# A change to a kernel

A Trainium2 kernel in raw Bass. Each change is traced through the code before it is run; then its result is given, and at the end why.

## The inputs

From the reference program:

~~~python
kernel_name = 'mk_perceiver_d2_seqx_r4_4dc64f'
~~~

The reference program's inputs, by name, type and shape:

~~~text
x: float32 [16, 64, 256]
ctx_1024: float32 [16, 1601, 256]
L0_xattn_Wq: float32 [256, 256]
L0_xattn_bq: float32 [256]
L0_xattn_Wk: float32 [256, 256]
L0_xattn_bk: float32 [256]
L0_xattn_Wv: float32 [256, 256]
L0_xattn_bv: float32 [256]
L0_attn_in_proj_w: float32 [1024, 256]
L0_attn_in_proj_b: float32 [1024]
L0_attn_conv_w: float32 [512, 1, 4]
L0_attn_conv_b: float32 [512]
L0_attn_x_proj_w: float32 [48, 512]
L0_attn_dt_proj_w: float32 [512, 16]
L0_attn_dt_proj_b: float32 [512]
L0_attn_A_log: float32 [512, 16]
L0_attn_D_param: float32 [512]
L0_attn_out_proj_w: float32 [256, 512]
L0_attn_out_proj_b: float32 [256]
L0_ffn_W_fc: float32 [1024, 256]
L0_ffn_W_proj: float32 [256, 1024]
L1_xattn_Wq: float32 [256, 256]
L1_xattn_bq: float32 [256]
L1_xattn_Wk: float32 [256, 256]
L1_xattn_bk: float32 [256]
L1_xattn_Wv: float32 [256, 256]
L1_xattn_bv: float32 [256]
L1_xattn_Wo: float32 [256, 256]
L1_xattn_bo: float32 [256]
L1_attn_Wq: float32 [256, 256]
L1_attn_bq: float32 [256]
L1_attn_Wk: float32 [256, 256]
L1_attn_bk: float32 [256]
L1_attn_Wv: float32 [256, 256]
L1_attn_bv: float32 [256]
L1_attn_Wo: float32 [256, 256]
L1_attn_bo: float32 [256]
L1_attn_Wtq: float32 [2, 256]
L1_attn_btq: float32 [2]
L1_attn_Wfq: float32 [256, 2]
L1_attn_bfq: float32 [256]
L1_ffn_gate_w: float32 [256, 8]
L1_ffn_gate_b: float32 [8]
L1_ffn_w1: float32 [8, 256, 256]
L1_ffn_b1: float32 [8, 256]
L1_ffn_w2: float32 [8, 256, 256]
L1_ffn_b2: float32 [8, 256]
~~~

## The kernel

This version passes the check below. Parts that the changes do not touch are left out, as marked.

~~~python
from contextlib import ExitStack
import numpy as np
import concourse.bass as bass
from concourse import mybir
F32 = mybir.dt.float32
F32R = mybir.dt.float32r
BF16 = mybir.dt.bfloat16
U32 = mybir.dt.uint32
ALU = mybir.AluOpType
ACT = mybir.ActivationFunctionType
AX = mybir.AxisListType
P = 128
B, L, D = 16, 64, 256
LK = 1601
TOK = B * L
TILES = TOK // P
KD = D // P
HALF = 512
# ... lines 19 to 28 left out
H, DH = 16, 16
# ... lines 30 to 44 left out
    def sb(name, shape, dt=F32):
        return ctx.enter_context(nc.sbuf_tensor(name, shape, dt))
    def ps(name, shape=(P, HALF), dt=F32):
        return ctx.enter_context(nc.psum_tensor(name, list(shape), dt))
    def sem(name):
        return ctx.enter_context(nc.semaphore(name))
# ... lines 51 to 54 left out
def rowvec(k, name):
    return k.rows[:, ROWV[name], :]
# ... lines 57 to 65 left out
def load_rest(e, k, i, r):
    for rows in (slice(0, 64), slice(64, REST)):
        e.dma_start(k.cR[r][rows, :, :], k.ctx[2 * i:2 * i + 2, MAIN + rows.start:MAIN + rows.stop, :].rearrange("b p d -> p b d")
# ... lines 69 to 83 left out
def cross_attention(nc, k, first_loads, columns, constants, loads):
    scale = 1.0 / float(D) ** 0.5
    with ExitStack() as ctx:
        sb, ps, sem = tools(nc, ctx)
# ... lines 88 to 93 left out
        qkT = sb("qkT", [P, KD, TOK])
# ... lines 95 to 103 left out
        on = sb("on", [P, D])
        onT = sb("onT", [P, KD, P])
        S = ps("S", [P, 4 * HALF])
# ... lines 107 to 352 left out
        def _(e):
            def keep_turned():
                e.wait_ge(s_fold, 1)
                e.activation(wqT[:, :, 0:D], O[:, :].rearrange("p (c n) -> p c n", c=KD), ACT.Copy).then_inc(s_fs, 1)
            def keep_bias():
                e.wait_ge(s_fold, 2)
                e.activation(qcol, tps[1][:, 0:KD], ACT.Copy).then_inc(s_fs, 1)
            def keep_fold():
                e.wait_ge(s_fold, 3)
                e.activation(wqk[:, :, :], tps[0][:, :].rearrange("p (c n) -> p c n", c=KD), ACT.Copy).then_inc(s_fs, 1)
# ... lines 363 to 377 left out
            def move_normed(n):
                e.wait_ge(s_tn, n + 1)
                src = (bank[0], bank[1], tps[0][:, :], tps[1][:, :])[n]
                e.activation(k.xT[:, :, 2 * n * P:(2 * n + 2) * P].rearrange("p c (u n) -> p c u n", u=2),
                             src.rearrange("p (u c n) -> p c u n", u=2, c=KD), ACT.Copy).then_inc(s_xT, 1)
# ... lines 383 to 386 left out
            def move_first(g, src):
                a, u = GROUPS[g][0] * P, len(GROUPS[g])
                e.wait_ge(s_t0, g + 1)
                e.activation(k.xT[:, :, a:a + u * P].rearrange("p c (u n) -> p c u n", u=u),
                             src.rearrange("p (u c n) -> p c u n", u=u, c=KD), ACT.Copy).then_inc(s_e0, 1)
# ... lines 392 to 412 left out
            for i in range(1, TILES + 2):
                if i >= 2:
# ... lines 415 to 417 left out
                    e.activation(onT[:, :, :], X[:, 0:D].rearrange("p (c n) -> p c n", c=KD), ACT.Copy
# ... lines 419 to 437 left out
        def _(e):
# ... lines 439 to 486 left out
            def evacuate(i, g):
# ... lines 488 to 491 left out
                rows = n_keys(c0)
                e.tensor_copy(pT[0:rows, c0:c0 + n, :],
                              tps[g % 2][0:rows, 0:n * P].rearrange("p (c n) -> p c n", n=P)).then_inc(s_te, 1)
# ... lines 495 to 578 left out
def load_states(e, m, g):
    h = UNITS[2 * g // DS][0]
    n = 2 * g % DS
    rows = m.b_dram[h, n:n + 2, :].rearrange("n t -> (n t)")
    e.dma_start(m.bs[g % SLOTS][:, :, :].rearrange("p n t -> p (n t)"),
                rows.unsqueeze(0).to_broadcast([P, 2 * HALF])).then_inc(m.s_bs[g % SLOTS], 16)
def mamba(nc, k, m, loads):
    with ExitStack() as ctx:
        sb, ps, sem = tools(nc, ctx)
# ... lines 588 to 592 left out
        S = [k.xn[:, 4:8, :].rearrange("p t d -> p (t d)")] + [k.w_in[:, i, :] for i in range(2)]
# ... lines 594 to 596 left out
        T = ps("T", [P, 2 * HALF])
# ... lines 598 to 664 left out
        def _(e):
            loads(e)
            for h in range(2):
# ... lines 668 to 671 left out
                e.dma_start(m.b_dram[h], m.rows[B_AT:B_AT + DS, h * HALF:(h + 1) * HALF]).then_inc(s_bd, 16)
# ... lines 673 to 721 left out
        def _(e):
# ... lines 723 to 746 left out
            def keep_rows(h):
                e.wait_ge(s_fp, pe_at["xj", h])
                e.activation(m.rows[:, h * HALF:(h + 1) * HALF], xq[h], ACT.Copy).then_inc(s_fa, 1)
# ... lines 750 to 819 left out
            def weigh(s, b):
# ... lines 821 to 823 left out
                for q in (2 * b, 2 * b + 1):
                    if q < 3 or not on_dve(s):
                        i = e.activation(weighed[s % 2][:, q * Q:(q + 1) * Q], T[:, q * Q:(q + 1) * Q], ACT.Copy,
# ... lines 827 to 829 left out
            e.activation(qT, Y[:, 0:HALF], ACT.Copy).then_inc(s_wt, 1)
            e.wait_ge(s_fp, pe_at["wT", 1])
            e.activation(kTb[:, :, 0:D], Y[:, HALF:2 * HALF].rearrange("p (c n) -> p c n", c=KD), ACT.Copy).then_inc(s_wt, 1)
            e.wait_ge(s_fp, pe_at["vo", 0])
            e.activation(vT, T[:, HALF:2 * HALF], ACT.Copy).then_inc(s_vo, 1)
# ... lines 835 to 838 left out
            e.activation(k.w5[0][:, :, :], qk[:, :, 0:D], ACT.Copy)
            e.activation(k.w5v[:, :, D + 2], qk[:, :, D], ACT.Copy)
            e.activation(k.bq5[:, :], Y[:, qk_at:qk_at + KD], ACT.Copy)
            e.activation(k.btq[:, 2:3], Y[:, qk_at + KD:qk_at + KD + 1], ACT.Copy).then_inc(s_qt, 1)
            e.wait_ge(s_fp, pe_at["vo", 1])
            e.activation(k.wfq[0:1, :], spare[0:1, 0:D], ACT.Copy)
            e.activation(k.w5v[:, :, 0:D], T[:, HALF:2 * HALF].rearrange("p (c n) -> p c n", c=KD), ACT.Copy).then_inc(s_vo, 1)
# ... lines 846 to 864 left out
        def _(e):
# ... lines 866 to 880 left out
            def keep_rows():
                e.wait_ge(s_fp, pe_at["xj", 1])
                e.tensor_copy(m.rows[:, HALF:2 * HALF], xq[1]).then_inc(s_xe, 1)
# ... lines 884 to 980 left out
        def _(e):
# ... lines 982 to 1038 left out
            def dt_proj(h):
# ... lines 1040 to 1045 left out
                for c in range(CH):
                    at = slice(2 * DS * c, 2 * DS * c + DTR)
                    i = e.matmul(dq[c], k.w_dt[at, :], m.rows[at, h * HALF:(h + 1) * HALF], start=True, stop=True)
# ... lines 1049 to 1063 left out
            e.wait_ge(k.s_w5, k.n_w5)
# ... lines 1065 to 1072 left out
            for t in range(TILES):
                i = e.transpose(T[:, t * 2 * DS:(t + 1) * 2 * DS], m.rows[32:64, t * P:(t + 1) * P], k.ident[32:64, 32:64])
# ... lines 1075 to 1135 left out
SPAN = 32
HC = H * SPAN // P
LEAD = 3
def ffn_and_heads(nc, k):
    beta, thr, spikes = 0.9, 1.0, 5
    scale = float(DH) ** -0.5
    with ExitStack() as ctx:
        sb, ps, sem = tools(nc, ctx)
# ... lines 1144 to 1173 left out
        on = sb("hon", [P, D])
# ... lines 1175 to 1179 left out
        S = k.banks
        T = [ps(f"hT{i}") for i in range(2)]
# ... lines 1182 to 1229 left out
        pe_steps = [("out", 2), ("t2", 0), ("t2", 1), *fc(0), ("t2", 2), ("out", 3), ("cb", 0), ("pr", 0), ("kp", 0),
                    ("cb", 1), *fc(1), ("t2", 3), ("vp", 0), ("pr", 1), *fc(2), ("t3", 0), ("kp", 1), ("pr", 2), *fc(3), ("t3", 1),
                    ("pr", 3), ("vp", 1), ("t3", 2), ("kp", 2), ("vp", 2), ("kp", 3), ("vp", 3), ("t3", 3),
                    ("qp",), ("row",), ("qk", 0), ("sum",), ("reT",), ("sumsq",), ("qk", 1), ("pf", 0), ("pf", 1)]
        ac_steps = [("r2", 1), ("x2", 0), ("x2", 1), ("r2", 2), *sq(0), ("x2", 2), ("cv", 0), ("r2", 3), ("y", 0),
                    *sq(1), ("r3", 0), ("x2", 3), ("v", 0), ("y", 1), *sq(2), ("x3", 0), ("r3", 1), ("y", 2), *sq(3), ("x3", 1),
                    ("r3", 2), ("y", 3), ("v", 1), ("x3", 2), ("v", 2), ("v", 3), ("r3", 3), ("x3", 3),
                    ("nrm",), ("qk", 0), ("reT",), ("qk", 1), ("std",)]
# ... lines 1238 to 1259 left out
        def _(e):
# ... lines 1261 to 1371 left out
            def scores(t, part):
# ... lines 1373 to 1380 left out
                for c in range(HC):
                    for j in (part, part + 2):
                        rows, h = slice(j * SPAN, j * SPAN + DH), j * HC + c
                        for b in range(2):
                            i = e.matmul(S[t % 2][64 * b:64 * b + 64, h * L:(h + 1) * L], qT[t % 4][rows, c, 64 * b:64 * b + 64],
                                         kT[t % 4][rows, c, 64 * b:64 * b + 64], start=part == 0 and c == 0, stop=False,
# ... lines 1387 to 1475 left out
            def phases(g):
                e.wait_ge(k.s_w5, k.n_w5)
# ... lines 1478 to 1492 left out
            def turn_phases():
# ... lines 1494 to 1497 left out
                done(j, "reT")
            def project_turned(g):
                ac("reT")
                for u in range(2):
                    t = 2 * g + u
                    j = e.matmul((ROW, QK[0])[g][:, u * D:(u + 1) * D], k.reT[:, t * P:(t + 1) * P], k.wfq[:, :],
# ... lines 1504 to 1576 left out
        def _(e):
# ... lines 1578 to 1584 left out
            def move_turned2(q):
                pe("t2", q)
                done(e.activation(k.xT[:, :, 2 * q * P:(2 * q + 2) * P].rearrange("p c (u n) -> p c u n", u=2),
                                  normed[q][:, :].rearrange("p (u c n) -> p c u n", u=2, c=KD), ACT.Copy), "x2", q)
# ... lines 1589 to 1599 left out
            def move_y(q):
# ... lines 1601 to 1603 left out
                done(e.activation(y[q % 2][:, :], yp[q % 2], ACT.Copy), "y", q)
            def move_values(p):
# ... lines 1606 to 1608 left out
                done(e.activation(k.vx[:, 2 * p:2 * p + 2, :, 0:DH], T[0][:, :].rearrange("p (u h d) -> p u h d", u=2, d=DH),
                                  ACT.Copy), "v", p)
# ... lines 1611 to 1614 left out
            def move_normed3(q):
                pe("t3", q)
                done(e.activation(k.xT[:, :, 2 * q * P:(2 * q + 2) * P].rearrange("p c (u n) -> p c u n", u=2),
                                  T[0][:, :].rearrange("p (u c n) -> p c u n", u=2, c=KD), ACT.Copy), "x3", q)
            def move_turned(t, g):
# ... lines 1620 to 1622 left out
                e.activation(pT[:, 4 * g:4 * g + 4, :], T[0][:, :].rearrange("p (u n) -> p u n", n=P), ACT.Copy
                             ).then_inc(s_te, 1)
            def move_out(t):
# ... lines 1626 to 1628 left out
                e.activation(onT[:, :, :], T[1][:, 0:D].rearrange("p (c n) -> p c n", c=KD), ACT.Copy).then_inc(s_oe, 1)
            def move_rotated(t, part):
# ... lines 1631 to 1634 left out
                e.activation(dst[:, :, :], T[1][:, :].rearrange("p (c n) -> p c n", n=P), ACT.Copy
# ... lines 1636 to 1643 left out
            def move_normed(n):
                e.wait_ge(s_tx, n + 1)
                e.activation(k.xT[:, :, 2 * n * P:(2 * n + 2) * P].rearrange("p c (u n) -> p c u n", u=2),
                             (O if n == 3 else T[1])[:, :].rearrange("p (u c n) -> p c u n", u=2, c=KD), ACT.Copy
# ... lines 1648 to 1652 left out
                    root(0)
                if tile(i - 2):
                    move_out(i - 2)
                if tile(i - 1):
                    move_turned(i - 1, 1)
                if tile(i + 2):
                    move_rotated(i + 2, 0)
                if i == 2:
                    root3(3)
                if tile(i):
                    exponentials(i)
                if tile(i + 2):
                    move_rotated(i + 2, 1)
                if i in (1, 5):
                    e.activation(warm[:, :], k.ident[:, 0:1], ACT.Sqrt)
                if i in (6, 7):
                    move_normed(i - 6)
            def move_phase(m):
                pe("qk", m)
                done(e.activation(k.w_in[:, m, 0:HALF], QK[m], ACT.Identity, bias=k.bq5[:, m:m + 1]), "qk", m)
            root2(1)
            move_turned2(0)
            move_turned2(1)
            root2(2)
            squares(0)
            move_turned2(2)
            pe("cb", 0)
            done(e.activation(bvT[:, :, :], X[:, 0:D].rearrange("p (c n) -> p c n", c=KD), ACT.Copy), "cv", 0)
            root2(3)
            move_y(0)
            squares(1)
            root3(0)
            move_turned2(3)
            move_values(0)
            move_y(1)
            squares(2)
            move_normed3(0)
            root3(1)
            move_y(2)
            squares(3)
            move_rotated(0, 0)
            move_normed3(1)
            root3(2)
            move_y(3)
            move_rotated(0, 1)
            move_rotated(1, 0)
            move_values(1)
            move_rotated(1, 1)
            move_normed3(2)
            step(0)
            move_values(2)
            move_values(3)
            step(1)
            step(2)
            move_normed3(3)
            for i in range(3, TILES + 1):
                step(i)
            ve("nrm2")
            done(e.activation(k.nrm[:, 1, first], k.nrm[:, 0, first], ACT.Sqrt), "nrm")
# ... lines 1712 to 1718 stand in the diff
            done(e.activation(std, var, ACT.Sqrt), "std")
            move_normed(2)
# ... lines 1721 to 1726 stand in the diff
            for r in range(2):
                e.memset(rot[r][:, :, DH:SPAN], 0.0).then_inc(s_z, 1)
            e.wait_ge(s_fp, pe_at["out", 3])
            for r in range(2):
                e.memset(v2[r][:, :, :, :, :], 0.0).then_inc(s_z, 1)
            hd = DH // 2
            sn = [k.trig[:, 1, i * hd:(i + 1) * hd].unsqueeze(1).to_broadcast([P, 2 * H, hd]) for i in range(2)]
            e.wait_ge(k.s_w4, k.n_w4)
            cs = k.trig[:, 0, :].unsqueeze(1).to_broadcast([P, 2 * H, DH])
            def turn_pairs(t):
                e.wait_ge(s_b, t + 1)
                e.wait_ge(s_fv, ve_at["k", t // 2])
                if t >= LEAD:
                    e.wait_ge(s_v2, t - LEAD + 1)
                if t >= 2:
                    e.wait_ge(s_rt, t - 1)
                e.tensor_tensor(t1[t % 2][:, :, :], k.qkb[:, t, :, :], cs, ALU.mult)
                e.tensor_tensor(t2[t % 2][:, :, 0:hd], k.qkb[:, t, :, hd:DH], sn[0], ALU.mult)
                e.tensor_tensor(t2[t % 2][:, :, hd:DH], k.qkb[:, t, :, 0:hd], sn[1], ALU.mult).then_inc(s_sn, 1)
            def spread_values(t):
                e.wait_ge(s_sn, min(t + LEAD, TILES))
                e.wait_ge(k.s_vs[t // 2 % 2], 32 * (t // 4 + 1))
                if t >= 2:
                    e.wait_ge(s_pv, t - 1)
                for u in range(2):
                    rows = slice(64 * u, 64 * u + 64)
                    for b in range(2):
                        src = (k.vx if b == u else k.vs)[rows, t, :, :].rearrange("p (h w) d -> p h w d", w=2)
                        j = e.tensor_copy(v2[t % 2][rows, :, b, u, :], src[:, :, u, :])
                j.then_inc(s_v2, 1)
            for t in range(LEAD):
                turn_pairs(t)
            for t in range(TILES):
                spread_values(t)
                if tile(t + LEAD):
                    turn_pairs(t + LEAD)
        @block.vector
        def _(e):
            bias = rowvec(k, "bq4").rearrange("p (h d) -> p h d", d=DH)
            e.wait_ge(k.s_w4, k.n_w4)
            pe = lambda *name: e.wait_ge(s_fp, pe_at[name])
            ac = lambda *name: e.wait_ge(s_fa, ac_at[name])
            own = lambda *name: e.wait_ge(s_fv, ve_at[name])
            def done(ins, *name):
                mark(ins, ve_at, "ve", s_fv, *name)
            def residual2(g):
                if g > 1:
                    pe("out", g)
                x = k.x[:, 2 * g:2 * g + 2, :].rearrange("p t d -> p (t d)")
                done(e.tensor_tensor(x, x, fp[1] if g == 1 else normed[g][:, :], ALU.add), "rs", g)
                own("rs", g)
                for t in (2 * g, 2 * g + 1):
                    j = tile_stats(e, k, t)
                done(j, "st2", g)
            def deviations2(q):
                ts = slice(2 * q, 2 * q + 2)
                own("st2", q)
                for t in (2 * q, 2 * q + 1):
                    j = e.bn_aggr(mv2[:, t, :], k.stats[:, t, :])
# ... lines 1786 to 2053 left out
def phase_and_experts(nc, k, out):
    scale = 1.0 / float(D) ** 0.5
    n_pairs = float(L * L)
    with ExitStack() as ctx:
        sb, ps, sem = tools(nc, ctx)
# ... lines 2059 to 2077 left out
        reT = k.reT
# ... lines 2079 to 2089 left out
        BK = [ps(f"BK{i}") for i in range(8)]
        HB, OB = BK[0:2], BK[2:4]
# ... lines 2092 to 2094 left out
        RE = 4
# ... lines 2096 to 2130 left out
        pe_steps = [("scores", 0), ("v", 0, 0), ("pT", 0), ("v", 0, 1), ("pv", 0, 0), ("pv", 0, 1), ("qk", 0), ("qp",),
                    ("qk", 1), ("row",), ("v", 1, 0), ("sum",), ("v", 1, 1), ("sumsq",), ("scores", 1), ("reT",),
                    ("pT", 1), ("pf", 0), ("pf", 1), ("pv", 1, 0), ("pv", 1, 1)]
        ac_steps = [("exp0", 0), ("exp", 0), ("v", 0, 0), ("pT", 0), ("v", 0, 1), ("qk", 0), ("qk", 1), ("nrm",),
                    ("v", 1, 0), ("v", 1, 1), ("std",), ("reT",), ("exp0", 1), ("exp", 1), ("pT", 1)]
# ... lines 2136 to 2167 left out
        def _(e):
# ... lines 2169 to 2171 left out
            def phases(g):
                ve("masked", 0)
                for t in (HT + 2 * g, HT + 2 * g + 1):
                    for c in range(KD):
                        i = e.matmul(BK[SUMS][:, 3 * t:3 * t + 3], k.xT[:, c, t * P:(t + 1) * P], k.w5v[:, c, D:D + 3],
# ... lines 2177 to 2179 left out
            def project(m):
                for c in range(KD):
                    i = e.matmul(BK[QK[m]][:, :], k.w5[0][:, c, m * P:(m + 1) * P], k.xT[:, c, HALF:TOK], start=c == 0, stop=c == 1)
                done(i, "qk", m)
            def spread_rows():
                ve("diag")
                done(e.matmul(BK[ROW][:, :], k.same_batch[:, :], diag.rearrange("p g t n -> p (g t n)"), start=True, stop=True),
                     "row")
            def batch_sum():
                ve("rowsum")
                done(e.matmul(BK[SUMS][:, 64:64 + HT], k.same_batch[:, :], rowsum[:, half(1)], start=True, stop=True), "sum")
            def batch_squares():
                ve("rowsq")
                done(e.matmul(BK[SUMS][:, 128:128 + HT], k.same_batch[:, :], rowsq[:, half(1)], start=True, stop=True), "sumsq")
            def scores(h):
                if h:
                    ac("v", 1, 1)
                for u, t in enumerate(tiles_of(h)):
                    for c in range(KD):
                        for b in range(2):
                            q = slice(t * P + 64 * b, t * P + 64 * b + 64)
                            i = e.matmul(BK[SC[h]][64 * b:64 * b + 64, u * L:(u + 1) * L], qT[:, c, q],
# ... lines 2202 to 2204 left out
            def turn_phases():
                ve("re")
                ac("v", 1, 0)
                for u, t in enumerate(tiles_of(1)):
                    i = e.transpose(BK[RE][0:5, u * P:(u + 1) * P], re[:, t, :], k.ident[:, :])
                done(i, "reT")
            def values(h, g, parts=(0, 1)):
                if h:
                    ac("qk", g)
                for u in parts:
                    t = HT * h + 2 * g + u
                    for c in range(KD):
                        i = e.matmul(BK[VB[h][g]][:, u * D:(u + 1) * D], k.xT[:, c, t * P:(t + 1) * P], k.w5v[:, c, 0:D],
# ... lines 2218 to 2220 left out
            def project_phase(g):
                ac("reT")
                if g:
                    ve("var")
                for u in range(2):
                    t = HT + 2 * g + u
                    i = e.matmul(BK[PF[g]][:, u * D:(u + 1) * D], reT[:, t * P:(t + 1) * P], k.wfq[:, :], start=True, stop=True)
                done(i, "pf", g)
            def turn(h):
# ... lines 2230 to 2232 left out
                for u, t in enumerate(tiles_of(h)):
                    i = e.transpose(BK[PT[h]][:, u * P:(u + 1) * P], pb[:, t, :], k.ident[:, :])
                done(i, "pT", h)
            def weigh(h, g):
# ... lines 2237 to 2240 left out
                for u in range(2):
                    t = HT * h + 2 * g + u
                    i = e.matmul(BK[PV[h][g]][:, u * D:(u + 1) * D], pT[:, t, :], v[:, t, :], start=True, stop=True)
                done(i, "pv", h, g)
            def turn_normed(h, g):
                e.wait_ge(s_xn, HT * h + 2 * g + 2)
                for u in range(2):
                    for c in range(KD):
                        i = e.transpose(BK[XN[h][g]][:, (2 * u + c) * P:(2 * u + c + 1) * P],
                                        k.xn[:, HT * h + 2 * g + u, c * P:(c + 1) * P], k.ident[:, :])
                i.then_inc(s_tp, 1)
            def scores_of_experts(h, g):
# ... lines 2253 to 2256 left out
                for u in (2 * g, 2 * g + 1):
                    t = HT * h + u
                    for c in range(KD):
                        i = e.matmul(BK[GATE[h]][:, u * E:(u + 1) * E], k.xT[:, c, t * P:(t + 1) * P], k.wg[:, c, :],
# ... lines 2261 to 2291 left out
            def turn_shares(h):
# ... lines 2293 to 2297 left out
                for u, t in enumerate(tiles_of(h)):
                    i = e.transpose(BK[CB[h]][0:E, u * P:(u + 1) * P], comb[:, t, :], k.ident[:, :])
                i.then_inc(s_cp, 1)
            def first_shares(h, g):
# ... lines 2302 to 2306 left out
                for u in range(2):
                    i = e.matmul(BK[SH[h][g]][:, u * D:(u + 1) * D], combT[h][:, (2 * g + u) * P:(2 * g + u + 1) * P],
# ... lines 2309 to 2347 left out
            values(1, 1, [1])
            first_shares(0, 1)
            batch_squares()
            output(0)
            scores(1)
            hidden(2)
            turn_phases()
            output(1)
            hidden(3)
            turn(1)
            project_phase(0)
            output(2)
            project_phase(1)
            hidden(4)
            weigh(1, 0)
            weigh(1, 1)
            output(3)
            hidden(5)
            output(4)
            hidden(6)
            output(5)
            turn_normed(1, 0)
            turn_normed(1, 1)
            hidden(7)
            scores_of_experts(1, 0)
            output(6, [0])
            scores_of_experts(1, 1)
            output(6, [1])
            hidden(8)
            turn_shares(1)
            output(7)
            first_shares(1, 0)
            hidden(9)
            first_shares(1, 1)
            for n in range(8, 2 * E):
                output(n)
                if n + 2 < 2 * E:
                    hidden(n + 2)
        @block.scalar
        def _(e):
            done = lambda ins, *name: mark(ins, ac_at, "ac", s_ac, *name)
            pe = lambda *name: e.wait_ge(s_pe, pe_at[name])
            ve = lambda *name: e.wait_ge(s_ve, ve_at[name])
            def large(j):
                e.wait_ge(k.s_w[j % SLOTS_W], 16 * (j // SLOTS_W + 1))
                e.activation(k.w_hi[j // 2][:, j % 2, :, :], k.raw[j % SLOTS_W][:, :, :], ACT.Copy).then_inc(s_hi, 1)
            def move(m):
                pe("qk", m)
                done(e.activation(qT[:, m, HALF:TOK], BK[QK[m]][:, :], ACT.Identity, bias=k.bq5[:, m:m + 1]), "qk", m)
            def move_values(h, g):
                pe("v", h, g)
                t = HT * h + 2 * g
                done(e.activation(flat(v[:, t:t + 2, :]), BK[VB[h][g]][:, :], ACT.Copy), "v", h, g)
            def norms():
                ve("nrm2")
                done(e.activation(nrm[:, 1, half(1)], nrm[:, 0, half(1)], ACT.Sqrt), "nrm")
            def spread():
                ve("var")
# ... lines 2406 to 2412 stand in the diff
                for b in range(2):
                    rows = slice(64 * b, 64 * b + 64)
                    done(e.activation(pb[rows, half(h), 64 * b:64 * b + 64], sm[rows, half(h), :], ACT.Exp, scale=scale),
                         ("exp0", "exp")[b], h)
            def move_probabilities(h):
                pe("pT", h)
                done(e.activation(pT[:, half(h), :], BK[PT[h]][:, :].rearrange("p (t n) -> p t n", n=P), ACT.Copy), "pT", h)
            def move_normed(h):
                for part in ("hi", "all"):
                    for g in range(2):
                        e.wait_ge(s_tp, 2 * h + g + 1)
                        t = HT * h + 2 * g
                        dst = (k.x_hi if part == "hi" else k.xT)[:, :, t * P:(t + 2) * P]
                        e.activation(dst.rearrange("p c (u n) -> p c u n", u=2),
                                     BK[XN[h][g]][:, :].rearrange("p (u c n) -> p c u n", u=2, c=KD), ACT.Copy).then_inc(s_xh, 1)
            def root(h):
                e.wait_ge(s_ln, 3 * h + 2)
                e.activation(sd[:, half(h)], veps[:, half(h)], ACT.Sqrt).then_inc(s_sd, 1)
            def rectify(n):
                h, x = divmod(n, E)
                for m in range(KD):
                    e.wait_ge(s_h, 2 * n + m + 1)
                    if n >= 1:
                        e.wait_ge(s_l, 2 * (n - 1) + m + 1)
                    if n >= 2:
                        e.wait_ge(s_o, 2 * n)
                    for dst in (hid[m][:, :], h_hi[n % 2][:, m, :]):
                        i = e.activation(dst, HB[m][:, :], ACT.Relu, bias=col(k, "b1", 2 * x + m))
                    i.then_inc(s_r, 1)
            def shares_across(h):
                e.wait_ge(s_cp, h + 1)
                e.activation(combT[h], BK[CB[h]][0:E, :], ACT.Copy).then_inc(s_ct, 1)
            e.activation(warm[:, :], k.ident[:, 0:1], ACT.Exp)
            exponentials(0)
            move_values(0, 0)
            move_probabilities(0)
            move_values(0, 1)
            e.activation(warm[:, :], k.ident[:, 0:1], ACT.Sqrt)
            large(0)
            large(1)
            large(2)
            large(3)
            root(0)
            move(0)
            move_normed(0)
            move(1)
            norms()
            rectify(0)
            large(4)
            rectify(1)
            move_values(1, 0)
            shares_across(0)
            move_values(1, 1)
            large(5)
            large(6)
            large(7)
            spread()
            move_phases()
            rectify(2)
            exponentials(1)
            large(8)
            rectify(3)
            move_probabilities(1)
            large(9)
            large(10)
            rectify(4)
            large(11)
            rectify(5)
            large(12)
            large(13)
            root(1)
            rectify(6)
            large(14)
            move_normed(1)
            large(15)
            rectify(7)
            rectify(8)
            shares_across(1)
            for n in range(9, 2 * E):
# ... lines 2492 to 2497 stand in the diff
                e.wait_ge(s_hi, j + 1)
                e.tensor_tensor(k.w_lo[j // 2][:, j % 2, :, :], k.raw[j % SLOTS_W][:, :, :],
                                k.w_hi[j // 2][:, j % 2, :, :].bitcast(F32), ALU.subtract).then_inc(s_lp, 1)
        @block.vector
        def _(e):
            pe = lambda *name: e.wait_ge(s_pe, pe_at[name])
            ac = lambda *name: e.wait_ge(s_ac, ac_at[name])
            def done(ins, *name):
                mark(ins, ve_at, "ve", s_ve, *name)
            def chain(ins, *name):
                done(ins, *name)
                e.wait_ge(s_ve, ve_at[name])
            def small_part(j):
                e.wait_ge(s_hi, j + 1)
                e.tensor_tensor(k.w_lo[j // 2][:, j % 2, :, :], k.raw[j % SLOTS_W][:, :, :],
                                k.w_hi[j // 2][:, j % 2, :, :].bitcast(F32), ALU.subtract).then_inc(s_lo, 1)
            wide = lambda a: a.unsqueeze(2).to_broadcast([P, HT, L])
            def phases():
                hs = half(1)
                pe("qp")
                chain(e.tensor_tensor(qp[:, hs, :], BK[SUMS][:, 3 * HT:6 * HT].rearrange("p (t g) -> p t g", g=3),
                                      k.btq[:, :].unsqueeze(1).to_broadcast([P, HT, 3]), ALU.add), "qp")
                chain(e.tensor_tensor(qsq[:, hs, :], qp[:, hs, 0:2], qp[:, hs, 0:2], ALU.mult), "qsq")
                done(e.tensor_tensor(nrm[:, 0, hs], qsq[:, hs, 0], qsq[:, hs, 1], ALU.add), "nrm2")
                for g in range(2):
                    i = e.tensor_tensor(diag[:, g], wide(qp[:, hs, g]),
                                        k.diag64[:, :].unsqueeze(1).to_broadcast([P, HT, L]), ALU.mult)
                done(i, "diag")
            def distances():
                hs = half(1)
                pe("row")
                for g in range(2):
                    i = e.tensor_tensor(dd[:, g], wide(qp[:, hs, g]),
                                        BK[ROW][:, g * HT * L:(g + 1) * HT * L].rearrange("p (t n) -> p t n", n=L), ALU.subtract)
                chain(i, "dd")
                chain(e.tensor_tensor(dq, dd, dd, ALU.mult), "dq")
                chain(e.tensor_tensor(dist[:, hs, :], dq[:, 0], dq[:, 1], ALU.add), "dist")
                done(e.reduce_sum(rowsum[:, hs], dist[:, hs, :], AX.X), "rowsum")
            def spreads():
                hs = half(1)
                ac("nrm")
                chain(e.tensor_scalar(nrm[:, 0, hs], nrm[:, 1, hs], 1e-12, None, ALU.max), "nrmx")
                chain(e.reciprocal(nrm[:, 1, hs], nrm[:, 0, hs]), "nri")
                done(e.scalar_tensor_tensor(re[:, hs, 1:3], qp[:, hs, 0:2], 0.1,
                                            nrm[:, 1, hs].unsqueeze(2).to_broadcast([P, HT, 2]), ALU.mult, ALU.mult), "re")
                pe("sum")
                chain(e.tensor_scalar(mean[:, hs], BK[SUMS][:, 64:64 + HT], 1.0 / n_pairs, None, ALU.mult), "mean")
                chain(e.tensor_tensor(dev[:, hs, :], dist[:, hs, :], wide(mean[:, hs]), ALU.subtract), "dev")
                chain(e.tensor_tensor(dev[:, hs, :], dev[:, hs, :], dev[:, hs, :], ALU.mult), "devsq")
                done(e.reduce_sum(rowsq[:, hs], dev[:, hs, :], AX.X), "rowsq")
            def masks():
                hs = half(1)
                o, a = ok[1][:, :, :], ady[:, :, :]
                chain(e.tensor_scalar(a, dd[:, 1], -4096.0, None, ALU.mult), "ady0")
                chain(e.scalar_tensor_tensor(a, dd[:, 1], 4096.0, a, ALU.mult, ALU.max), "ady")
                pe("sumsq")
                e.wait_ge(s_ve, ve_at["rowsq",])
                done(e.tensor_scalar(var[:, hs], BK[SUMS][:, 128:128 + HT], 1.0 / (n_pairs - 1.0), None, ALU.mult), "var")
                chain(e.scalar_tensor_tensor(o, dd[:, 0], -1.0, a, ALU.mult, ALU.is_le), "ok")
# ... lines 2557 to 2568 left out
            def shift(h):
                hs = half(h)
                pe("scores", h)
                for u, t in enumerate(tiles_of(h)):
                    i = e.scalar_tensor_tensor(sm[:, t, :], BK[SC[h]][:, u * L:(u + 1) * L], qp[:, t, 2:3], ok[h][:, u, :],
# ... lines 2574 to 2580 left out
            def denominators(h):
                ac("exp", h)
                ts = half(h)
                for b in range(2):
                    rows = slice(64 * b, 64 * b + 64)
                    i = e.reduce_sum(tot[rows, ts], pb[rows, ts, 64 * b:64 * b + 64], AX.X)
                chain(i, "den", h)
                done(e.reciprocal(ri[:, ts], tot[:, ts]), "ri", h)
            def add_phases(g):
# ... lines 2590 to 2592 left out
                done(e.tensor_tensor(x, x, BK[PF[g]][:, :], ALU.add), "pf", g)
            def residuals(h, g):
# ... lines 2595 to 2598 left out
                for u in range(2):
                    t = HT * h + 2 * g + u
                    i = e.scalar_tensor_tensor(k.x[:, t, :], BK[PV[h][g]][:, u * D:(u + 1) * D], ri[:, t:t + 1], k.x[:, t, :],
# ... lines 2602 to 2626 left out
            def choose(h):
# ... lines 2628 to 2633 left out
                then(e.tensor_tensor(score[:, hs, :], BK[GATE[h]][:, 0:HT * E].rearrange("p (t x) -> p t x", x=E),
# ... lines 2635 to 2658 left out
            def add_shares(h):
                for g in range(2):
# ... lines 2661 to 2666 left out
                    e.tensor_tensor(x, x, BK[SH[h][g]][:, :], ALU.add).then_inc((s_a, s_b1)[h], 1)
# ... lines 2668 to 2687 left out
            small_part(0)
            rest_of_normed(0)
            small_part(1)
            distances()
            rest_of_hidden(0)
            choose(0)
            rest_of_hidden(1)
            spreads()
            add_shares(0)
            masks()
            add_output(0)
            rest_of_hidden(2)
            shift(1)
            add_normed()
            add_output(1)
            rest_of_hidden(3)
            denominators(1)
            add_phases(0)
            add_output(2)
            add_phases(1)
            rest_of_hidden(4)
            residuals(1, 0)
            residuals(1, 1)
            add_output(3)
            rest_of_hidden(5)
            add_output(4)
            normalise(1)
            rest_of_hidden(6)
            add_output(5)
            rest_of_hidden(7)
            rest_of_normed(1)
            choose(1)
            add_output(6)
            rest_of_hidden(8)
            add_output(7)
            rest_of_hidden(9)
            add_shares(1)
            for n in range(8, 2 * E):
                add_output(n)
                if n + 2 < 2 * E:
                    rest_of_hidden(n + 2)
def perceiver(nc, t, out):
    with ExitStack() as ctx:
        sb, ps, sem = tools(nc, ctx)
        k = Names()
        k.ctx, k.ctxT = t["ctx"], t["ctxT"]
        k.x = sb("x", [P, TILES, D])
        k.xn = sb("xn", [P, TILES, D])
        k.xT = sb("xT", [P, KD, TOK])
        k.ident = sb("ident", [P, P])
        k.cols = sb("cols", [P, NCOLS])
        k.rows = sb("rows", [P, NROWS, D])
        k.b_dram = nc.dram_tensor("b_rows", (2, DS, HALF), F32, kind="Internal").ap()
        k.trig = sb("trig", [P, 2, DH])
        k.causal = sb("causal", [P, L])
        k.masked16 = sb("masked16", [P, L], BF16)
        k.ident16 = sb("ident16", [P, P], BF16)
        k.same_batch = sb("same_batch", [P, P])
# ... lines 2746 to 2758 stand in the diff
        k.n_w4 = 16 * (5 + KD)
        k.s_w2 = sem("s_w2")
        k.n_w2 = 16 * 7 + 1
        k.s_ws = sem("s_ws")
        k.s_wi = sem("s_wi")
        k.s_out = sem("s_out")
        k.s_bv = sem("s_bv")
        k.s_rows, k.s_const, k.s_w0, k.s_wv = (sem(n) for n in ("s_rows", "s_const", "s_w0", "s_wv"))
        k.s_x = [sem(f"s_x{i}") for i in range(len(FIRST))]
        k.s_d0 = sem("s_d0")
        k.n_ident = k.n_const = 5 + 3 + 3 + E
        k.n_w0 = 48
        k.w_in = sb("w_in", [P, KD, 2 * DI])
        k.xz = sb("xz", [P, 2, HALF])
        k.w_xp = sb("w_xp", [P, CH, P])
        k.w_dt = sb("w_dt", [P, P])
        k.w_out = sb("w_out", [P, CH, D])
        ctx1 = ctx.enter_context(ExitStack())
        sb1, _, _ = tools(nc, ctx1)
        k.wq0, k.wk0T, k.wv0 = (sb1(n, [P, KD, D]) for n in ("wq0", "wk0T", "wv0"))
        k.cT = [sb1(f"cT{r}", [P, 2, KD, LK]) for r in range(2)]
        k.cN = [sb1(f"cN{r}", [P, 2, ROWS, D]) for r in range(2)]
        k.cR = [sb1(f"cR{r}", [REST, 2, D]) for r in range(2)]
        k.s_dR = [sem(f"a_dR{r}") for r in range(2)]
        k.w_v0 = t["wv0"]
        k.s_dT = [sem(f"a_dT{r}") for r in range(2)]
        k.s_dN = [sem(f"a_dN{r}") for r in range(2)]
        def load_vectors(e, a, b, s):
            e.dma_start(k.rows[:, a:b, :].rearrange("p r d -> p (r d)"),
                        t["rows"][a:b].rearrange("r d -> (r d)").unsqueeze(0).to_broadcast([P, (b - a) * D])
                        ).then_inc(s, 16)
        def early_loads(e):
            e.dma_start(k.w_in[:, :, :], t["w_in"].rearrange("(c p) n -> p c n", p=P)).then_inc(k.s_wi, 16)
            e.dma_start(k.w_xp[:, :, 0:DTR + DS], t["w_xp"][:, 0:DTR + DS].rearrange("(c p) n -> p c n", p=P)
                        ).then_inc(k.s_w2, 16)
            e.dma_start(k.w_xp[:, :, C_AT:C_AT + DS], t["w_xp"][:, DTR + DS:DTR + 2 * DS].rearrange("(c p) n -> p c n", p=P)
                        ).then_inc(k.s_w2, 16)
            for c in range(CH):
                e.dma_start(k.w_dt[2 * DS * c:2 * DS * c + DTR, :], t["w_dt"][:, c * P:(c + 1) * P]).then_inc(k.s_w2, 16)
# ... lines 2798 to 2803 stand in the diff
            e.dma_start(k.wg[:, :, :], t["wg"].rearrange("(c p) n -> p c n", p=P)).then_inc(k.s_w6, 16)
            e.dma_start(k.gateb[:, :], t["gateb"].unsqueeze(0).to_broadcast([P, E])).then_inc(k.s_w6, 16)
            e.dma_start(k.b2[:, :], t["b2"]).then_inc(k.s_w6, 16)
        def first_loads(e):
            tiles = t["x"].rearrange("b l d -> (b l) d").rearrange("(t p) d -> p t d", p=P)
            def load_tokens(f):
                ts = slice(FIRST[f][0], FIRST[f][-1] + 1)
                e.dma_start(k.x[:, ts, :], tiles[:, ts, :]).then_inc(k.s_x[f], 16)
            load_tokens(0)
            for n, w in (("wq0", k.wq0), ("wk0T", k.wk0T)):
                e.dma_start(w[:, :, :], t[n].rearrange("(c p) n -> p c n", p=P)).then_inc(k.s_w0, 16)
            load_columns(e, k, 0, 0, slice(0, 2 * HALF), k.s_d0)
            load_tokens(1)
            load_columns(e, k, 0, 0, slice(2 * HALF, LK))
            load_tokens(2)
            load_columns(e, k, 1, 1)
            load_vectors(e, 0, 1, k.s_bv)
        def columns(e):
            e.dma_start(k.cols[:, :], t["cols"]).then_inc(k.s_w0, 16)
        def constants(e):
            n = 0
            def chain(ins):
                nonlocal n
                n += 1
                ins.then_inc(k.s_const, 1)
                e.wait_ge(k.s_const, n)
            def keep(m, op, fill, base, pattern, mult):
                chain(e.affine_select(out=m, in_=m, compare_op=op, fill=fill, base=base,
                                      pattern=pattern, channel_multiplier=mult))
            chain(e.memset(k.ident[:, :], 0.0))
            keep(k.ident[:, :], ALU.not_equal, 1.0, 0, [[-1, P]], 1)
            for a in (80, 112):
                i = e.memset(k.w_xp[:, :, a:a + DS], 0.0)
            i.then_inc(k.s_w2, 1)
            chain(e.memset(k.causal[:, :], 1.0))
            for b in range(2):
                keep(k.causal[64 * b:64 * b + 64, :], ALU.is_ge, 0.0, 0, [[-1, L]], 1)
            chain(e.memset(k.diag64[:, :], 0.0))
            for b in range(2):
                keep(k.diag64[64 * b:64 * b + 64, :], ALU.not_equal, 1.0, 0, [[-1, L]], 1)
            chain(e.memset(k.same_batch[:, :], 0.0))
            for b in range(2):
# ... lines 2846 to 2851 stand in the diff
        sb4, sb3 = (tools(nc, c)[0] for c in (ctx4, ctx3))
        k.w5v = sb4("w5v", [P, KD, D + 3])
        k.w5 = [k.w5v[:, :, 0:D] if i == 2 else sb4(f"w5{i}", [P, KD, D]) for i in range(4)]
        k.qp = sb4("qp", [P, TILES, 3])
        k.qsq = sb4("qsq", [P, TILES, 2])
        k.bq5 = sb4("bq5", [P, KD])
        k.re = sb4("re", [P, TILES, 5])
# ... lines 2859 to 2865 stand in the diff
        k.w4 = [sb3(f"w4{i}", [P, KD, D]) for i in range(4)]
        k.c0T = sb3("c0T", [P, KD, TOK])
        k.w_fc = sb3("w_fc", [P, KD, FF])
        k.w_pr = sb3("w_pr", [P, FM, D])
        def late_weights(e):
            e.dma_start(k.w_fc[:, :, :], t["w_fc"].rearrange("(c p) n -> p c n", p=P)).then_inc(k.s_w3, 16)
            e.dma_start(k.w_pr[:, :, :], t["w_pr"].rearrange("(c p) n -> p c n", p=P)).then_inc(k.s_w3, 16)
            for i in range(4):
                e.dma_start(k.w4[i][:, :, :], t[f"w4{i}"].rearrange("(c p) n -> p c n", p=P)).then_inc(k.s_w4, 16)
            e.dma_start(k.w5v[:, :, D:D + 2], t["wtq"].rearrange("(c p) n -> p c n", p=P)).then_inc(k.s_w5, 16)
            for i in range(4):
                e.dma_start(k.w5[i][:, :, :], t[f"w5{i}"].rearrange("(c p) n -> p c n", p=P)).then_inc(k.s_w5, 16)
            for c in range(KD):
                e.dma_start(k.c0T[:, c, :].rearrange("p (b n) -> p b n", n=L),
                            t["ctxT"][:, c * P:(c + 1) * P, 0:L].rearrange("b p n -> p b n")).then_inc(k.s_w4, 16)
        k.mv2 = sb3("mv2", [P, TILES, 2])
        k.veps2, k.sd2 = (sb3(n, [P, TILES]) for n in ("veps2", "sd2"))
        k.gated = sb3("gated", [P, CH, HALF])
        pctx = ctx.enter_context(ExitStack())
        _, ps, _ = tools(nc, pctx)
        k.banks = [ps(f"hS{i}", [P, 2 * HALF]) for i in range(2)]
        with ExitStack() as mctx:
            sb, _, _ = tools(nc, mctx)
            m = Names()
            m.b_dram = k.b_dram
            m.rows = k.xn[:, 0:4, :].rearrange("p t d -> p (t d)")
            m.u, m.sres, m.delta, m.du = (sb(n, [P, CH, TOK]) for n in ("u", "sres", "delta", "du"))
            m.diagD = sb("diagD", [P, CH, P])
            m.negA = sb("negA", [P, CH, DS])
            m.bs = [sb(f"bs{i}", [P, 2, HALF]) for i in range(SLOTS)]
            m.s_bs = [sem(f"n_bs{i}") for i in range(SLOTS)]
            mamba(nc, k, m, late_weights)
        with ExitStack() as wctx:
            sb, _, _ = tools(nc, wctx)
            k.qkb = sb("qkb", [P, TILES, 2 * H, DH])
            k.vx = sb("vx", [P, TILES, H, DV])
            k.vs = sb("vs", [P, TILES, H, DV])
            k.s_vs = [sem(f"s_vs{p}") for p in range(2)]
            ffn_and_heads(nc, k)
        pctx.close()
        ctx3.close()
        with ExitStack() as ectx:
            sb, _, _ = tools(nc, ectx)
            k.w_experts = (t["w1"], t["w2"])
            k.raw = [sb(f"raw_w{r}", [P, KD, D]) for r in range(SLOTS_W)]
            k.w_hi = [sb(f"w_hi{x}", [P, 2, KD, D], F32R) for x in range(E)]
            k.w_lo = [sb(f"w_lo{x}", [P, 2, KD, D], F32R) for x in range(E)]
            k.x_hi, k.x_lo = (sb(n, [P, KD, TOK], F32R) for n in ("x_hi", "x_lo"))
            k.s_w = [sem(f"e_w{i}") for i in range(SLOTS_W)]
            phase_and_experts(nc, k, out)
def rotary():
    half = DH // 2
    inv = (1.0 / 10000.0 ** (np.arange(half, dtype=np.float32) / half)).astype(np.float32)
    ang = np.arange(L, dtype=np.float32)[:, None] * inv[None, :]
    cos, sin = np.cos(ang), np.sin(ang)
    table = np.stack([np.concatenate([cos, cos], 1), np.concatenate([-sin, sin], 1)], 1)
    return np.concatenate([table, table], 0).astype(np.float32)
def layout(inputs):
    a = {n: np.asarray(v) for n, v in inputs.items()}
    T = np.transpose
# ... lines 2926 to 2933 left out
    rows = [a[n] for n in ("L0_xattn_bv", "L0_attn_out_proj_b", "L1_xattn_bq", "L1_xattn_bk", "L1_xattn_bv",
                           "L1_xattn_bo", "L1_attn_bv", "L1_attn_bo", "L1_attn_bfq")]
    return {
        "x": a["x"], "ctx": a["ctx_1024"], "ctxT": T(a["ctx_1024"], (0, 2, 1)),
        "cols": np.concatenate(cols, axis=1), "rows": np.stack(rows),
# ... lines 2939 to 2943 left out
        "wtq": T(a["L1_attn_Wtq"]), "wfq": T(a["L1_attn_Wfq"]), "btq": a["L1_attn_btq"],
# ... lines 2945 to 2961 left out
~~~

## The check

Each version is built for the chip and then run in the instruction-level simulator with its race detector on. The run must end, and the outputs must be finite and agree with the reference within bounds. A version can fail by a data race, a semaphore race, a deadlock, NaN or inf, wrong values, a read of memory that it has not written, or a refusal by the build. The simulator fills memory that was never written with NaN and refuses most reads of bytes that still belong to an earlier tile.

## Change 1, to the kernel above

~~~diff
--- before.py
+++ after.py
@@ -1712,7 +1712,7 @@
             move_phase(0)
             step(TILES + 1)
             pe("reT")
-            done(e.activation(k.reT[:, 0:HALF], T[0][0:5, :], ACT.Copy), "reT")
+            done(e.activation(k.reT[0:5, 0:HALF], T[0][0:5, :], ACT.Copy), "reT")
             root(1)
             move_phase(1)
             ve("var")
@@ -1721,6 +1721,7 @@
             move_normed(3)
         @block.gpsimd
         def _(e):
+            e.memset(k.reT[:, 0:HALF], 0.0)
             e.memset(k.vx[:, :, :, DH:DV], 1.0).then_inc(s_z, 1)
             for c, a in ((0, 1.0), (3, 1.0), (4, 0.1)):
                 e.memset(k.re[:, :, c], a)
@@ -2406,7 +2407,7 @@
                 done(e.activation(std[:, half(1)], var[:, half(1)], ACT.Sqrt), "std")
             def move_phases():
                 pe("reT")
-                done(e.activation(reT[:, HALF:TOK], BK[RE][0:5, :], ACT.Copy), "reT")
+                done(e.activation(reT[0:5, HALF:TOK], BK[RE][0:5, :], ACT.Copy), "reT")
             def exponentials(h):
                 ve("sub", h)
                 e.wait_ge(s_z, h + 1)
@@ -2492,6 +2493,7 @@
                 rectify(n)
         @block.gpsimd
         def _(e):
+            e.memset(reT[:, HALF:TOK], 0.0)
             for h in range(2):
                 e.memset(pb[:, HT * h:HT * (h + 1), :], 0.0).then_inc(s_z, 1)
             for j in range(ON_DVE, 2 * E):
@@ -2746,13 +2748,14 @@
         k.diag64 = sb("diag64", [P, L])
         k.iota8 = sb("iota8", [P, E])
         k.stats = sb("stats", [P, TILES, 6])
-        k.wfq = sb("wfq", [5, D])
+        k.wfq = sb("wfq", [P, D])
         k.btq = sb("btq", [P, 3])
         k.wg = sb("wg", [P, KD, E])
         k.gateb = sb("gateb", [P, E])
         k.b2 = sb("b2", [E, D])
         k.s_w5, k.s_w6 = sem("s_w5"), sem("s_w6")
         k.n_w5 = 16 * 8
+        k.s_wz = sem("s_wz")
         k.n_w6 = 16 * 3
         k.s_w3, k.s_w4 = sem("s_w3"), sem("s_w4")
         k.n_w3 = 32
@@ -2798,6 +2801,7 @@
             e.dma_start(k.w_out[:, :, :], t["w_out"].rearrange("(c p) n -> p c n", p=P)).then_inc(k.s_w2, 16)
             load_vectors(e, 1, NROWS, k.s_rows)
             e.dma_start(k.trig[:, :, :], t["trig"]).then_inc(k.s_w4, 16)
+            e.wait_ge(k.s_wz, 1)
             e.dma_start(k.wfq[1:3, :], t["wfq"]).then_inc(k.s_w5, 16)
             e.dma_start(k.wfq[3:5, :], t["rows"][ROWV["bo5"]:ROWV["bfq"] + 1]).then_inc(k.s_w5, 16)
             e.dma_start(k.btq[:, 0:2], t["btq"].unsqueeze(0).to_broadcast([P, 2])).then_inc(k.s_w5, 16)
@@ -2846,6 +2850,7 @@
                 chain(e.memset(k.same_batch[64 * b:64 * b + 64, 64 * b:64 * b + 64], 1.0))
             for i in range(E):
                 chain(e.memset(k.iota8[:, i:i + 1], float(i)))
+            e.memset(k.wfq[:, :], 0.0).then_inc(k.s_wz, 1)
         cross_attention(nc, k, first_loads, columns, constants, early_loads)
         ctx1.close()
         ctx4, ctx3 = (ctx.enter_context(ExitStack()) for _ in range(2))
@@ -2859,7 +2864,7 @@
         k.nrm = sb4("nrm", [P, 2, TILES])
         k.small = sb4("small", [P, 8, TILES])
         k.shares = k.w_out[:, :, :].rearrange("p (m a) n -> p m (a n)", a=2)
-        k.reT = k.rows[0:5, 0:4, :].rearrange("p r d -> p (r d)")
+        k.reT = k.rows[:, 0:4, :].rearrange("p r d -> p (r d)")
         k.dist = k.rows[:, 4:6, :].rearrange("p r d -> p (r d)").rearrange("p (t n) -> p t n", n=L)
         k.dev, k.sm = (k.xz[:, i, :].rearrange("p (t n) -> p t n", n=L) for i in range(2))
         k.ok = k.w_xp[:, :, 0:L]
~~~

### Trace

1. The hunks in order.
   - ffn_and_heads, scalar: the `"reT"` copy now names partitions `0:5` of `k.reT[:, 0:HALF]` explicitly.
   - ffn_and_heads, gpsimd: a first instruction `e.memset(k.reT[:, 0:HALF], 0.0)`, with no increment.
   - phase_and_experts, scalar: the same slicing for `reT[0:5, HALF:TOK]`.
   - phase_and_experts, gpsimd: a first instruction `e.memset(reT[:, HALF:TOK], 0.0)`, with no increment.
   - `k.wfq` goes from `[5, D]` to `[P, D]`; semaphore `k.s_wz` is new.
   - `early_loads`: `e.wait_ge(k.s_wz, 1)` before the two `wfq` DMAs.
   - `constants`: a last `e.memset(k.wfq[:, :], 0.0).then_inc(k.s_wz, 1)`.
   - `k.reT` widens from partitions 0:5 to all 128 of `k.rows[:, 0:4, :]`.

2. Shapes of the widened matmuls. `project_turned` uses `k.reT[:, t * P:(t + 1) * P]` with `k.wfq[:, :]`: [128, 128] stationary and [128, 256] moving, contraction 128 on both sides. `project_phase` has the same pair with t = 4..7. The output is 256 fp32 columns, within one 2 KiB bank, and both operands start at partition 0. The transposes still write `BK[RE][0:5, ...]`, and the copies read `T[0][0:5, :]` and `BK[RE][0:5, :]` into `[0:5, 512]`. Source and destination shapes agree, so the operands are legal.

3. Space. `[5, D]` fp32 takes 1024 bytes in its partitions, and a tensor of few partitions still reserves those bytes across all 128. `[P, D]` takes the same 1024 bytes. `k.reT` is a view and allocates nothing, so no growth occurs.

4. Contents of `wfq`. The memset zeroes partitions 0..127. The DMAs then write 1:3 and 3:5, and mamba's scalar engine writes `k.wfq[0:1, :]`. Partitions 5..127 stay 0.0. Can the memset land after a DMA? The issuing engine waits for `s_wz >= 1`, which only the memset's completion supplies, so the DMAs follow it. A later load into 0:1 by ACT is step 5.

5. Is `e.activation(k.wfq[0:1, :], ...)` ordered after the memset? ACT first waits for `pe_at["vo", 1]`. PE has `e.wait_ge(k.s_w5, k.n_w5)` in mamba, ahead of the printed transposes; exactly where it stands relative to "vo" 1 is partly left out. The `s_w5` total is 128 = 16 x 8: two `wfq` DMAs, `btq`, `wtq` and four `w5`. The full count therefore includes DMAs issued after `s_wz`. The weights `w5` that this fold multiplies come under the same count, so the PE wait must precede the fold. That gives the chain memset, s_wz, DMA, s_w5, PE, ACT. It closes.

6. Can the new wait hang? `constants` uses `affine_select` and memsets, each followed by a wait on its own `s_const`; nothing in it waits on a load. Its count is 2 + 3 + 3 + 3 + E = 11 + E, equal to `n_const = 5 + 3 + 3 + E`; the new memset is not chained, so the count does not move. The engine that calls `loads` in cross_attention is left out. If it is another queue, it blocks only until the constants finish. If it is the same engine after `constants`, it passes at once. Only a call ahead of `constants` on the same engine would hang, and no printed line shows that. `s_wz` has one increment of 1 and one wait for 1, so no other increment can meet it.

7. Does the ffn memset destroy live data? Columns 0:512 of `reT` are rows 0 and 1 of `k.rows`: `L0_xattn_bv` and `L0_attn_out_proj_b`. The ffn vector code takes `rowvec(k, "bq4")`, from row 2 onward. Could the mamba output bias, row 1, still be wanted, since "out" 2 and 3 run in ffn? `residual2` is `x, x, fp[1] if g == 1 else normed[g][:, :]` with ALU.add: x plus PSUM, with no row operand. The bias must enter elsewhere. The "out" matmuls of ffn are left out, so a bias folded in through them cannot be excluded by a printed line; nothing printed reads row 1 in ffn.

8. Is that memset ordered after earlier users of rows 0 and 1, including the DMA of `load_vectors(e, 1, NROWS, k.s_rows)`? The next Pool instruction writes `k.vx`, allocated where mamba's freed tensor `m.sres` lay, with no wait printed before it. That code is sound only if one block's end orders all engines before the next begins, and the same ordering covers the new memset. The printed start of ffn's vector engine waits for `s_w4`, not `s_rows`, before its rows are used, which points to an `s_rows` wait in an earlier block. It closes as far as the lines allow.

9. Is the ACT write of `k.reT[0:5, 0:HALF]` after the Pool memset? The memset has no increment, but Pool's following `k.vx` memset increments `s_z`, and `turn_pairs` increments `s_sn`. Could an increment on a later Pool instruction leave the earlier memset unfinished? The Trainium skill makes each Q7 core strict FIFO over its own 16 partitions, and completion needs all eight cores. So a later full-partition instruction's completion implies that every core finished its share of the earlier one. `turn_pairs(0)` uses all 128 partitions. The rotation feeds the key and query transposes, then scores, and ACT's `exponentials` and `move_rotated` depend on those before `step(TILES + 1)`. The `"reT"` copy comes after that step. PE reads after `ac("reT")`, so it sees zeros in 5..127 and data in 0..4.

10. The second memset covers rows 2 and 3, `bq4` and `bk4`, at the start of phase_and_experts. Their printed use is in ffn, whose block has ended; `k.dist` takes rows 4:6 and is not touched. On Pool it precedes the `pb` memsets with `s_z` increments. ACT executes `e.wait_ge(s_z, h + 1)` in `exponentials(0)`, long before `move_phases()`, and the `pb` memset spans 128 partitions. The write of `reT[0:5, HALF:TOK]` is ordered after the zeros, and `project_phase(0)` waits `ac("reT")`. Columns 0:512 are read only in ffn for t = 0..3 and 512:1024 only here, so each half is zeroed before its readers.

11. Numbers. Each product gains 123 terms of 0.0 x 0.0. Both factors are zeroed on those partitions, so no stale or NaN byte enters, and the result is unchanged.

12. Weighing. Nothing printed yields a certain fault. The riskiest new access is the early zeroing of rows 0 and 1 on all 128 partitions in ffn. `residual2`, with no row operand, speaks for its safety, and the ordering with ACT comes from later Pool increments. The residual doubts are an unseen read of row 1 in ffn, which would give wrong values or a race, and the unseen position of `loads`. The forecast is a pass.

Verdict before the run: it passes the check (chance of passing: 80 in 100).

### Result

The version passed the check. It also gave the right result on a Trainium2 chip.

## Why change 1 passed

A near version failed with a data race:

~~~text
RaceCondition: Single-core race (core 0)
WRITE(wfq) without proper synchronization with prior op WRITE(wfq) which is Pool instruction #27, but this WRITE is only synchronized with Pool instructions through #26. The current op is SDMA packets on HWDGE queue of SP (qSPDynamicHW) engines 0,1 (#50 on engine 0).
Prior Instruction I-907 :  PL Memset wait:S[s_const]>=19 out=[dt.float32@wfq_set:[[256, 128], [1, 256]]] mode=Const constant=0  update:S[s_w5]++1
[cut]
~~~

From that version to this one:

~~~diff
--- before.py
+++ after.py
@@ -2755,5 +2755,6 @@
         k.b2 = sb("b2", [E, D])
         k.s_w5, k.s_w6 = sem("s_w5"), sem("s_w6")
-        k.n_w5 = 16 * 8 + 1
+        k.n_w5 = 16 * 8
+        k.s_wz = sem("s_wz")
         k.n_w6 = 16 * 3
         k.s_w3, k.s_w4 = sem("s_w3"), sem("s_w4")
@@ -2801,4 +2802,5 @@
             load_vectors(e, 1, NROWS, k.s_rows)
             e.dma_start(k.trig[:, :, :], t["trig"]).then_inc(k.s_w4, 16)
+            e.wait_ge(k.s_wz, 1)
             e.dma_start(k.wfq[1:3, :], t["wfq"]).then_inc(k.s_w5, 16)
             e.dma_start(k.wfq[3:5, :], t["rows"][ROWV["bo5"]:ROWV["bfq"] + 1]).then_inc(k.s_w5, 16)
@@ -2849,5 +2851,5 @@
             for i in range(E):
                 chain(e.memset(k.iota8[:, i:i + 1], float(i)))
-            e.memset(k.wfq[:, :], 0.0).then_inc(k.s_w5, 1)
+            e.memset(k.wfq[:, :], 0.0).then_inc(k.s_wz, 1)
         cross_attention(nc, k, first_loads, columns, constants, early_loads)
         ctx1.close()
~~~

The widened matmuls contract over 128 partitions of `k.wfq` and `k.reT`, so partitions 5 to 127 must add nothing to the sums; the change zeroes them in both. The riskiest place is `wfq`: the Pool memset covers the whole tensor, while two DMAs write `k.wfq[1:3, :]` and `k.wfq[3:5, :]`. If the zeros landed last, those rows would be lost.

`e.memset(k.wfq[:, :], 0.0).then_inc(k.s_wz, 1)` and `e.wait_ge(k.s_wz, 1)` before the DMAs fix the order.

The near version counted the memset in `s_w5` and set `k.n_w5 = 16 * 8 + 1`. Readers waiting for that total would see both writers finished, but nothing ordered the writers. The message names that pair: the Pool memset I-907 with `S[s_w5]++1`, and a later WRITE of `wfq` from the SP queue, synchronized only through Pool instruction #26, one short of #27.

The rule comes from the message and the code: overlapping writes by Pool and a DMA need a wait between them, and a total checked by a reader does not supply it.

The `reT` zeros need no semaphore of their own. Later Pool memsets or tensor operations over all 128 partitions carry increments, and the Trainium skill's TensorE page calls GPSIMD strict FIFO per Q7 core.

The trace in hindsight. The forecast was right. Step 4 decided it: the DMAs wait for the increment that only the memset's completion supplies. One detail of step 6 is false: the two `k.w_xp` memsets in `constants` are not chained and have no wait on `s_const` after them; they carry one increment of `s_w2`. The count and the forecast do not depend on it. Recounted: 2 + 3 + 3 + 3 + E equals 11 + E, and the message's `S[s_const]>=19` gives E = 8; eight loads give `s_w5` 128; 128 - 5 leaves 123 zero terms.

Step 6 left open which engine calls `loads`; the message puts the DMA on SP and the memset on Pool, so SP merely waits. Steps 7 and 8 rested on left-out "out" matmuls and on ordering at the block boundary, and the ACT chain in step 9 on left-out waits. The simulator pass and the right chip result found no harm there, though the unseen lines remain unread.

To carry over. When a tensor is zeroed whole and DMAs then fill part of it, check that the issuing queue waits for the memset before the DMAs; adding the memset to the semaphore total that readers wait for orders the readers only.
